# Expert-output scatter of the mixture-of-experts stage: how finished rows are placed into the pair buffer in DRAM

A Trainium2 kernel in raw Bass, reviewed for correctness before it was run.

## The reference

~~~python
import numpy as np
import jax
import jax.numpy as jnp
def _softmax(x, axis=-1):
    return jax.nn.softmax(x, axis=axis)
def _gelu(x):
    return jax.nn.gelu(x, approximate=True)
def _silu(x):
    return jax.nn.silu(x)
def _sigmoid(x):
    return jax.nn.sigmoid(x)
def _layernorm(x, axis=-1, eps=1e-05):
    m = jnp.mean(x, axis=axis, keepdims=True)
    v = jnp.var(x, axis=axis, keepdims=True)
    return (x - m) / jnp.sqrt(v + eps)
def _scatter_add(tgt, idx, src, axis=0):
    return tgt.at[idx].add(src)
def _segment_sum(src, seg, n):
    return jax.ops.segment_sum(src, seg, n)
kernel_name = 'mk_vit_tower_d1_tok_img768_r4_a4e7ed'
def setup_inputs(seed: int=0):
    np.random.seed(seed)
    _w = jnp.asarray
    def _rec_inputs():
        import jax
        import jax.numpy as jnp
        _rk = jax.random.key(seed)
        x = -0.000596345 + 1.00056 * jax.random.normal(jax.random.fold_in(_rk, 1), (16, 3, 64, 64), jnp.float32)
        return x
    x = _rec_inputs()
    def _L0_tok_setup():
        import jax, jax.numpy as jnp
        import numpy as np
        B = 16
        IMG = 64
        CH = 3
        EMBED = 64
        GP = 16
        PRE = [1, 2, 4]
        N_LEVELS = 3
        FUSED = EMBED * N_LEVELS
        def hilbert_flat_indices(n):
            t = np.arange(n * n, dtype=np.int64)
            x = np.zeros(n * n, dtype=np.int64)
            y = np.zeros(n * n, dtype=np.int64)
            s = 1
            while s < n:
                rx = 1 & t // 2
                ry = 1 & (t ^ rx)
                swap = ry == 0
                flip = swap & (rx == 1)
                x = np.where(flip, s - 1 - x, x)
                y = np.where(flip, s - 1 - y, y)
                x2 = np.where(swap, y, x)
                y2 = np.where(swap, x, y)
                x, y = (x2, y2)
                x = x + s * rx
                y = y + s * ry
                t = t // 4
                s *= 2
            return y * n + x
        def _level(x, idx, W, b, p, gp):
            Bsz, C, H, _ = x.shape
            h = H // p
            t = x.reshape(Bsz, C, h, p, h, p).transpose(0, 2, 4, 3, 5, 1).reshape(Bsz, h * h, p * p * C)
            t = t[:, idx]
            t = t.reshape(Bsz, h * h // gp, gp * p * p * C)
            return t @ W.T + b
        def _interp_linear(x, n_out):
            L = x.shape[1]
            pos = (jnp.arange(n_out, dtype=jnp.float32) + 0.5) * (L / n_out) - 0.5
            pos = jnp.clip(pos, 0.0, L - 1)
            i0 = jnp.floor(pos).astype(jnp.int32)
            i1 = jnp.minimum(i0 + 1, L - 1)
            w = (pos - i0).astype(x.dtype)
            return x[:, i0] * (1.0 - w)[None, :, None] + x[:, i1] * w[None, :, None]
        key = jax.random.key(seed)
        ks = jax.random.split(key, 9)
        inp = {'x': jax.random.normal(ks[0], (B, CH, IMG, IMG), jnp.float32)}
        for i, p in enumerate(PRE):
            din = CH * p * p * GP
            inp[f'W{i}'] = jax.random.normal(ks[1 + 2 * i], (EMBED, din), jnp.float32) * din ** (-0.5)
            inp[f'b{i}'] = jax.random.normal(ks[2 + 2 * i], (EMBED,), jnp.float32) * 0.02
        inp['Wf'] = jax.random.normal(ks[7], (FUSED, FUSED), jnp.float32) * FUSED ** (-0.5)
        inp['bf'] = jax.random.normal(ks[8], (FUSED,), jnp.float32) * 0.02
        for i, p in enumerate(PRE):
            inp[f'idx{i}'] = jnp.asarray(hilbert_flat_indices(IMG // p), jnp.int32)
        return inp
    _L0_tok_all = _L0_tok_setup()
    _L0_tok_in = {k: v for k, v in _L0_tok_all.items() if k in ('W0', 'b0', 'W1', 'b1', 'W2', 'b2', 'Wf', 'bf', 'idx0', 'idx1', 'idx2')}
    del _L0_tok_all
    def _L0_attn_setup():
        import jax, jax.numpy as jnp
        import numpy as np
        EMBED = 192
        HEADS = 12
        HEAD_DIM = EMBED // HEADS
        LN_EPS = 1e-05
        key = jax.random.key(seed)
        k1, k2, k3 = jax.random.split(key, 3)
        B, T = (2, 1024)
        x = jax.random.normal(k1, (B, T, EMBED), dtype=jnp.float32)
        w_qkv = jax.random.normal(k2, (EMBED, 3 * EMBED), dtype=jnp.float32) * EMBED ** (-0.5)
        w_out = jax.random.normal(k3, (EMBED, EMBED), dtype=jnp.float32) * EMBED ** (-0.5)
        b_out = jnp.zeros((EMBED,), dtype=jnp.float32)
        ln_g = jnp.ones((EMBED,), dtype=jnp.float32)
        ln_b = jnp.zeros((EMBED,), dtype=jnp.float32)
        return {'x': x, 'w_qkv': w_qkv, 'w_out': w_out, 'b_out': b_out, 'ln_g': ln_g, 'ln_b': ln_b}
    _L0_attn_all = _L0_attn_setup()
    _L0_attn_in = {k: v for k, v in _L0_attn_all.items() if k in ('w_qkv', 'w_out', 'b_out', 'ln_g', 'ln_b')}
    del _L0_attn_all
    def _L0_ffn_setup():
        import jax, jax.numpy as jnp
        import numpy as np
        D_MODEL = 192
        N_EXPERTS = 16
        TOP_K = 2
        D_FF = 4 * D_MODEL
        B, L = (4, 512)
        key = jax.random.key(seed)
        ks = jax.random.split(key, 6)
        s_in = 1.0 / np.sqrt(D_MODEL)
        s_ff = 1.0 / np.sqrt(D_FF)
        x = jax.random.normal(ks[0], (B, L, D_MODEL), dtype=jnp.float32)
        Wr = jax.random.uniform(ks[1], (N_EXPERTS, D_MODEL), jnp.float32, -s_in, s_in)
        W1 = jax.random.uniform(ks[2], (N_EXPERTS, D_MODEL, D_FF), jnp.float32, -s_in, s_in)
        b1 = jax.random.uniform(ks[3], (N_EXPERTS, D_FF), jnp.float32, -s_in, s_in)
        W2 = jax.random.uniform(ks[4], (N_EXPERTS, D_FF, D_MODEL), jnp.float32, -s_ff, s_ff)
        b2 = jax.random.uniform(ks[5], (N_EXPERTS, D_MODEL), jnp.float32, -s_ff, s_ff)
        return {'x': x, 'Wr': Wr, 'W1': W1, 'b1': b1, 'W2': W2, 'b2': b2}
    _L0_ffn_all = _L0_ffn_setup()
    _L0_ffn_in = {k: v for k, v in _L0_ffn_all.items() if k in ('Wr', 'W1', 'b1', 'W2', 'b2')}
    del _L0_ffn_all
    return {'x': x, 'L0_tok_W0': _L0_tok_in['W0'], 'L0_tok_b0': _L0_tok_in['b0'], 'L0_tok_W1': _L0_tok_in['W1'], 'L0_tok_b1': _L0_tok_in['b1'], 'L0_tok_W2': _L0_tok_in['W2'], 'L0_tok_b2': _L0_tok_in['b2'], 'L0_tok_Wf': _L0_tok_in['Wf'], 'L0_tok_bf': _L0_tok_in['bf'], 'L0_tok_idx0': _L0_tok_in['idx0'], 'L0_tok_idx1': _L0_tok_in['idx1'], 'L0_tok_idx2': _L0_tok_in['idx2'], 'L0_attn_w_qkv': _L0_attn_in['w_qkv'], 'L0_attn_w_out': _L0_attn_in['w_out'], 'L0_attn_b_out': _L0_attn_in['b_out'], 'L0_attn_ln_g': _L0_attn_in['ln_g'], 'L0_attn_ln_b': _L0_attn_in['ln_b'], 'L0_ffn_Wr': _L0_ffn_in['Wr'], 'L0_ffn_W1': _L0_ffn_in['W1'], 'L0_ffn_b1': _L0_ffn_in['b1'], 'L0_ffn_W2': _L0_ffn_in['W2'], 'L0_ffn_b2': _L0_ffn_in['b2']}
def reference(x, L0_tok_W0, L0_tok_b0, L0_tok_W1, L0_tok_b1, L0_tok_W2, L0_tok_b2, L0_tok_Wf, L0_tok_bf, L0_tok_idx0, L0_tok_idx1, L0_tok_idx2, L0_attn_w_qkv, L0_attn_w_out, L0_attn_b_out, L0_attn_ln_g, L0_attn_ln_b, L0_ffn_Wr, L0_ffn_W1, L0_ffn_b1, L0_ffn_W2, L0_ffn_b2):
    import jax
    import jax.numpy as jnp
    def _L0_tok_ref(x, W0, b0, W1, b1, W2, b2, Wf, bf, idx0, idx1, idx2):
        import jax, jax.numpy as jnp
        import numpy as np
        B = 16
        IMG = 64
        CH = 3
        EMBED = 64
        GP = 16
        PRE = [1, 2, 4]
        N_LEVELS = 3
        FUSED = EMBED * N_LEVELS
        def hilbert_flat_indices(n):
            t = np.arange(n * n, dtype=np.int64)
            x = np.zeros(n * n, dtype=np.int64)
            y = np.zeros(n * n, dtype=np.int64)
            s = 1
            while s < n:
                rx = 1 & t // 2
                ry = 1 & (t ^ rx)
                swap = ry == 0
                flip = swap & (rx == 1)
                x = np.where(flip, s - 1 - x, x)
                y = np.where(flip, s - 1 - y, y)
                x2 = np.where(swap, y, x)
                y2 = np.where(swap, x, y)
                x, y = (x2, y2)
                x = x + s * rx
                y = y + s * ry
                t = t // 4
                s *= 2
            return y * n + x
        def _level(x, idx, W, b, p, gp):
            Bsz, C, H, _ = x.shape
            h = H // p
            t = x.reshape(Bsz, C, h, p, h, p).transpose(0, 2, 4, 3, 5, 1).reshape(Bsz, h * h, p * p * C)
            t = t[:, idx]
            t = t.reshape(Bsz, h * h // gp, gp * p * p * C)
            return t @ W.T + b
        def _interp_linear(x, n_out):
            L = x.shape[1]
            pos = (jnp.arange(n_out, dtype=jnp.float32) + 0.5) * (L / n_out) - 0.5
            pos = jnp.clip(pos, 0.0, L - 1)
            i0 = jnp.floor(pos).astype(jnp.int32)
            i1 = jnp.minimum(i0 + 1, L - 1)
            w = (pos - i0).astype(x.dtype)
            return x[:, i0] * (1.0 - w)[None, :, None] + x[:, i1] * w[None, :, None]
        Ws = [(idx0, W0, b0, PRE[0]), (idx1, W1, b1, PRE[1]), (idx2, W2, b2, PRE[2])]
        outs = [_level(x, idx, W, b, p, GP) for idx, W, b, p in Ws]
        n_tokens = outs[0].shape[1]
        outs = [outs[0]] + [_interp_linear(o, n_tokens) for o in outs[1:]]
        y = jnp.concatenate(outs, axis=-1)
        return y @ Wf.T + bf
    def _L0_attn_ref(x, w_qkv, w_out, b_out, ln_g, ln_b):
        import jax, jax.numpy as jnp
        import numpy as np
        EMBED = 192
        HEADS = 12
        HEAD_DIM = EMBED // HEADS
        LN_EPS = 1e-05
        B, T, E = x.shape
        qkv = jnp.einsum('bte,ef->btf', x, w_qkv)
        q, k, v = jnp.split(qkv, 3, axis=-1)
        def split_heads(t):
            return t.reshape(B, T, HEADS, HEAD_DIM).transpose(0, 2, 1, 3)
        q, k, v = map(split_heads, (q, k, v))
        scores = jnp.einsum('bhtd,bhsd->bhts', q, k) / jnp.sqrt(jnp.float32(HEAD_DIM))
        attn = jax.nn.softmax(scores, axis=-1)
        out = jnp.einsum('bhts,bhsd->bhtd', attn, v)
        out = out.transpose(0, 2, 1, 3).reshape(B, T, E)
        y = jnp.einsum('bte,ef->btf', out, w_out) + b_out
        mu = jnp.mean(y, axis=-1, keepdims=True)
        var = jnp.var(y, axis=-1, keepdims=True)
        y = (y - mu) * jax.lax.rsqrt(var + LN_EPS) * ln_g + ln_b
        return y
    def _L0_ffn_ref(x, Wr, W1, b1, W2, b2):
        import jax, jax.numpy as jnp
        import numpy as np
        D_MODEL = 192
        N_EXPERTS = 16
        TOP_K = 2
        D_FF = 4 * D_MODEL
        B, L = (4, 512)
        logits = jnp.einsum('bld,ed->ble', x, Wr)
        probs = jax.nn.softmax(logits, axis=-1)
        top_p, top_idx = jax.lax.top_k(probs, TOP_K)
        gating = jnp.sum(jax.nn.one_hot(top_idx, N_EXPERTS, dtype=probs.dtype) * top_p[..., None], axis=-2)
        gate_e = jnp.moveaxis(gating, -1, 0)
        def step(y, params):
            W1e, b1e, W2e, b2e, ge = params
            h = jax.nn.gelu(jnp.einsum('bld,df->blf', x, W1e) + b1e, approximate=False)
            out = jnp.einsum('blf,fd->bld', h, W2e) + b2e
            return (y + ge[..., None] * out, None)
        y0 = jnp.zeros_like(x)
        y, _ = jax.lax.scan(step, y0, (W1, b1, W2, b2, gate_e))
        return x + y
    h = _L0_tok_ref(x, L0_tok_W0, L0_tok_b0, L0_tok_W1, L0_tok_b1, L0_tok_W2, L0_tok_b2, L0_tok_Wf, L0_tok_bf, L0_tok_idx0, L0_tok_idx1, L0_tok_idx2)
    h = h + _L0_attn_ref(_layernorm(h, axis=-1), L0_attn_w_qkv, L0_attn_w_out, L0_attn_b_out, L0_attn_ln_g, L0_attn_ln_b)
    h = h + _L0_ffn_ref(_layernorm(h, axis=-1), L0_ffn_Wr, L0_ffn_W1, L0_ffn_b1, L0_ffn_W2, L0_ffn_b2)
    return h
_drawn_inputs = setup_inputs
def setup_inputs(seed=0):
    import zlib
    import numpy as np
    out = dict(_drawn_inputs(seed))
    spreads = {'L0_attn_b_out': (0.0, 0.1), 'L0_attn_ln_g': (1.0, 0.2), 'L0_attn_ln_b': (0.0, 0.1)}
    factors = {'L0_ffn_Wr': 3.468,
     'L0_ffn_W1': 3.513,
     'L0_ffn_b1': 8.0,
     'L0_ffn_W2': 3.254,
     'L0_ffn_b2': 8.0}
    for name, (base, spread) in spreads.items():
        noise = np.random.default_rng([zlib.crc32(name.encode()), seed]).standard_normal(out[name].shape)
        drawn = base * np.exp(spread * noise) if base else spread * noise
        out[name] = jnp.asarray(drawn.astype(out[name].dtype))
    for name, factor in factors.items():
        out[name] = (out[name] * factor).astype(out[name].dtype)
    return out
~~~

## The kernel before

This version passed the check below.

Parts that the change does not touch are left out, as marked.

~~~python
import concourse.bass as bass
from concourse import mybir
from contextlib import ExitStack
def vit_tower(nc, x0, x1, x2, w0t, w1t, w2t, b012, wft, bf, idx0, idx1, idx2, w_qkv, w_out, b_out, ln_g, ln_b,
              wrt, ew1, eb1, ew2, eb2, c_ident, c_tri, c_interp1, c_interp2, c_iota, out):
    fp32, bf16, i32, u32 = mybir.dt.float32, mybir.dt.bfloat16, mybir.dt.int32, mybir.dt.uint32
    ALU, ACT, AX = mybir.AluOpType, mybir.ActivationFunctionType, mybir.AxisListType
    ds = bass.ds
    P = 128
    B, T, E = out.shape
    TT = T // P
    NT = B * TT
    GP = 16
    C0, C1, C2 = (a.shape[1] // B for a in (x0, x1, x2))
    T1, T2 = idx1.shape[0] // GP, idx2.shape[0] // GP
    EM = w0t.shape[1]
    KH = E // 2
    HD, HEADS = 16, E // 16
    U, HU = 4, HEADS // 4
    HH = HEADS // 2
    G, GU = HEADS // 4, 4
    TURN, READY = (1, 0, 3, 2), (2, 4, 4)
    NPART = 3
    QPART, KPART = (0, 1, 2, 0, 1, 0), (0, 0, 0, 1, 1, 2)
    KS = len(QPART) * HD
    KM = KS + NPART
    X0, X1, X2 = GP * C0, GP * C1, GP * C2
    QC = 2 * E // P
    STAGE = (slice(0, 2), slice(2, QC))
    RUNS = {0: ((0, 0, P), (1, 0, E - P), (1, E - P, P)), 1: ((2, 0, P),)}
# ... lines 31 to 33 left out
    NE, _, FF = ew1.shape
    FC = FF // P
    TOPK = 2
    PAIRS = TOPK * NT
    NTILE = PAIRS + NE - 1
    SEG = P + NT * P
    RW, PR = E + 16, 16
    OFF = 2 * NT * P + P + 2 * P * PR
    EPS = 1e-5
    SCALE = 1.0 / HD ** 0.5
    slot_d = nc.dram_tensor("slot_rows", (NE * SEG + P * PR, RW), fp32).ap()
    g1_d = nc.dram_tensor("level1_patches", (idx1.shape[0], x1.shape[1]), fp32).ap()
    g2_d = nc.dram_tensor("level2_patches", (idx2.shape[0], x2.shape[1]), fp32).ap()
    o2_d = nc.dram_tensor("level2_rows", (B * T2, E), fp32).ap()
    qk_d = nc.dram_tensor("qk_parts", (2, 2, NPART, E, T), bf16).ap()
    KR, HC = E - P, FC // 2
    w1c_d = nc.dram_tensor("up_rest", (NE, P, FF // 2), fp32).ap()
    NW = 3
    NTOK, FIRST = NT * P, NT * P + P
    pair_d = nc.dram_tensor("pair_rows", (2 * OFF, E), fp32).ap()
    ctx = ExitStack()
    with ctx:
        def sb(name, shape, dt=fp32):
            return ctx.enter_context(nc.sbuf_tensor(name, shape, dt))
        def ps(name, shape):
            return ctx.enter_context(nc.psum_tensor(name, shape, fp32))
        def sem(name):
            return ctx.enter_context(nc.semaphore(name))
# ... lines 62 to 215 left out
        NB = 4
        xt = [late([P, RW]) for b in range(NB)]
        t_dst = late([P, NTILE], i32)
        xtT = [late([P, 2, P]) for p in range(2)]
        after_onehot = carve(pixels, n_pixels)
        hT = [after_onehot([P, FF]) for p in range(2)]
        ysum = [late([P, E]) for b in range(NB)]
        CT, NC = 4, NT // 4
        end = carve(shared, n_shared)
        pair0, pair1 = end([P, NT, E]), end([P, NT, E])
        BK = ps("BK", [P, 8, 512])
        S, ST, M0, M1 = BK[:, 0:HU, :], BK[:, HU:2 * HU, :], BK[:, 6, :], BK[:, 7, :]
        H = [[BK[:, 2 * p + c // HC, c % HC * P:(c % HC + 1) * P] for c in range(FC)] for p in range(2)]
        XT = [BK[:, 4 + p, :] for p in range(2)]
        Y = [BK[:, 6 + p, 0:E] for p in range(2)]
# ... lines 231 to 241 left out
        N_QK = 16 * (NPART + len(KPART))
        n_const = 16 * 19
        block = ctx.enter_context(nc.Block())
        LAST = B - 1
        def over_images(eng, step, low, high, first, drain=None):
            def present(i):
                return lambda d: 0 <= i + d < B
# ... lines 249 to 266 left out
        def moe_loads(sp):
# ... lines 268 to 279 left out
            def rows(t):
                at = sp.value_load(rowi[0:1, t:t + 1], min_val=0, max_val=NE * SEG + P * PR - P)
                if t == 0:
                    for p in range(2):
                        sp.wait_ge(s[f"st_id{p}"], 16 * TOPK * TT * B // 2 + 16)
                wait_prev(sp, s["m_xT"], t - NB + 1)
                sp.dma_start(xt[t % NB][:, :], slot_d[ds(at, P), :]).then_inc(s[f"m_x{t % NB}"], 16)
            def chosen(t):
                e = sp.value_load(tab[0:1, t:t + 1], min_val=0, max_val=NE - 1)
# ... lines 289 to 304 left out
                sp.dma_start(b2b[w][:, :], eb2[ds(e, 1), :].rearrange("a d -> (a d)").partition_broadcast(P),
                             cond=new) \
                    .then_inc(s[f"m_b{w}"], 16)
            before = chosen(0)
            rows(0)
            rows(1)
            first(0, *before)
            for t in range(1, NTILE):
                now = chosen(t)
                first(t, *now)
                if t + 1 < NTILE:
                    rows(t + 1)
                second(t - 1, *before)
                before = now
            second(NTILE - 1, *before)
            for b in range(NB):
                sp.wait_ge(s[f"m_sc{b}"], 16 * ((NTILE - b + NB - 1) // NB))
            for c in range(NC):
                at = slice(c * CT, (c + 1) * CT)
                for dst, row in ((pair0, 0), (pair1, FIRST)):
                    sp.dma_start(dst[:, at, :], pair_d[row:row + NTOK, :].rearrange("(p t) e -> p t e", t=NT)[:, at, :]) \
                        .then_inc(s[f"ld_p{c}"], 16)
            for c in range(NC):
                sp.wait_ge(s["c_out"], c + 1)
                sp.dma_start(out.rearrange("b (t p) e -> p (b t) e", p=P)[:, c * CT:(c + 1) * CT, :],
                             hr[:, c * CT:(c + 1) * CT, :]).then_inc(s["out_done"], 16)
            sp.wait_ge(s["out_done"], 16 * NC)
        def moe_tensor(pe):
            pe.wait_ge(s["dve_cnt"], B)
            nc.tensor.matmul(M1[:, 0:NE], ones16[:, :], cum[:, B % 2, 0, :], start=True, stop=True).then_inc(s["pe_tot"], 1)
            pe.wait_ge(s["r_diagd"], 3)
            nc.tensor.matmul(BK[:, 0, 0:3 * P], ones[:, :], r_diag[:, :, :].rearrange("p k t -> p (k t)"),
                             start=True, stop=True).then_inc(s["pe_row"], 1)
            pe.wait_ge(s["ld_b1"], 16)
            pe.wait_ge(s["r_hot"], 1)
            for c in range(FC):
                last = nc.tensor.matmul(BK[:, 1, c * NTILE:(c + 1) * NTILE], b1r[:, c * P:(c + 1) * P], b1e[:, :],
                                        start=True, stop=True)
            last.then_inc(s["pe_b1"], 1)
            pe.wait_ge(s["dve_b1"], 1)
            def rows_T(t):
                p, r = t % 2, t % NB
                pe.wait_ge(s[f"m_x{r}"], 16 * (t // NB) + 16)
                wait_prev(pe, s["m_xT"], t - 1)
                nc.tensor.matmul(XT[p][:, 0:P], xt[r][:, 0:P], ident[:, :], start=True, stop=True, is_transpose=True)
                nc.tensor.matmul(XT[p][0:KR, P:2 * P], xt[r][:, P:E], ident[:, :],
                                 start=True, stop=True, is_transpose=True).then_inc(s["m_tr"], 1)
            def up(t):
                p, w = t % 2, t % NW
                pe.wait_ge(s["m_xT"], t + 1)
                pe.wait_ge(s[f"m_wa{w}"], 32 * (t // NW) + 64)
                wait_prev(pe, s["m_gelu"], t - 1)
                for c in range(FC):
                    nc.tensor.matmul(H[p][c], w1a[w][:, c * P:(c + 1) * P], xtT[p][:, 0, :],
                                     start=(c % HC == 0), stop=False, skip_group_check=True)
                for c in range(HC):
                    for h in range(2):
                        k = slice(h * KR, (h + 1) * KR)
                        last = nc.tensor.matmul(H[p][h * HC + c], w1c[w][k, c * P:(c + 1) * P], xtT[p][k, 1, :],
                                                start=False, stop=True, skip_group_check=True)
                last.then_inc(s["m_s1"], 1)
            def down(t):
                p, w = t % 2, t % NW
                pe.wait_ge(s["m_gelu"], t + 1)
                pe.wait_ge(s[f"m_wb{w}"], 16 * (t // NW) + 32)
                wait_prev(pe, s["m_y"], t - 1)
                for c in range(FC):
                    last = nc.tensor.matmul(Y[p], hT[p][:, c * P:(c + 1) * P], w2b[w][:, c, :],
                                            start=(c == 0), stop=(c == FC - 1))
                last.then_inc(s["m_s2"], 1)
            rows_T(0)
            up(0)
            rows_T(1)
            for t in range(1, NTILE):
                up(t)
                if t + 1 < NTILE:
                    rows_T(t + 1)
                down(t - 1)
            down(NTILE - 1)
        def moe_scalar(act):
            nc.scalar.activation(warm[:, :], epsc[:, 0:1], ACT.Gelu)
            act.wait_ge(s["dve_b1"], 1)
            for t in range(NTILE):
                p = t % 2
                act.wait_ge(s["m_s1"], t + 1)
                wait_prev(act, s["m_s2"], t - 1)
                for c in range(FC):
                    last = nc.scalar.activation(hT[p][:, c * P:(c + 1) * P], H[p][c], ACT.Gelu, bias=b1t[:, c, t:t + 1])
                last.then_inc(s["m_gelu"], 1)
        def moe_vector(dve):
            done = [0]
            def then(ins):
                done[0] += 1
                ins.then_inc(s["r_dve"], 1)
                dve.wait_ge(s["r_dve"], done[0])
            V = nc.vector
            dve.wait_ge(s["pe_tot"], 1)
            V.tensor_scalar(tot[:, 0:NE], M1[:, 0:NE], float(-P), None, ALU.add)
            then(V.tensor_scalar(r_ci[:, :], M1[:, 0:NE], -1.0, None, ALU.add))
            then(V.tensor_scalar(r_ti[:, :], r_ci[:, :], P.bit_length() - 1, None, ALU.arith_shift_right))
            then(V.tensor_copy(r_te[0][:, :], r_ti[:, :]))
            c, d, sh = 0, 1, 1
            while sh < NE:
                V.tensor_copy(r_te[d][:, 0:sh], r_te[c][:, 0:sh])
                then(V.tensor_tensor(r_te[d][:, sh:NE], r_te[c][:, sh:NE], r_te[c][:, 0:NE - sh], ALU.add))
                c, d, sh = d, c, 2 * sh
            ends = r_te[c]
            then(V.tensor_scalar(r_le[:, :], ends[:, :], pid[:, 0:1], None, ALU.is_le))
            V.tensor_tensor(r_st[:, :], r_le[:, :], ends[:, :], ALU.mult)
            then(V.tensor_reduce(r_e[:, :], r_le[:, :], AX.X, ALU.add))
            V.tensor_reduce(r_s[:, :], r_st[:, :], AX.X, ALU.max)
            then(V.tensor_scalar(r_oh[:, :], iota[:, 0:NE + 1], r_e[:, 0:1], None, ALU.is_equal))
            V.tensor_tensor(r_x4[:, 0:1], pid[:, :], r_s[:, :], ALU.subtract)
            then(V.tensor_tensor(r_oh[:, :], r_oh[:, :], tot[:, :], ALU.mult))
            V.tensor_scalar(r_x4[:, 1:2], r_x4[:, 0:1], float(P), float(P), ALU.mult, ALU.add)
            then(V.tensor_reduce(r_t[:, :], r_oh[:, :], AX.X, ALU.add))
            then(V.tensor_tensor(r_t[:, :], r_t[:, :], r_x4[:, 1:2], ALU.min))
            V.tensor_tensor(r_x4[:, 2:3], r_x4[:, 1:2], r_t[:, :], ALU.subtract)
            V.scalar_tensor_tensor(r_x4[:, 3:4], r_e[:, :], float(SEG), r_t[:, :], ALU.mult, ALU.add)
            then(V.tensor_scalar(r_e[:, :], r_e[:, :], float(NE - 1), None, ALU.min))
            V.tensor_scalar(r_diag[:, 0, :], ident[:, :], r_e[:, 0:1], None, ALU.mult).then_inc(s["r_diagd"], 1)
            V.tensor_scalar(r_diag[:, 1, :], ident[:, :], r_x4[:, 3:4], None, ALU.mult).then_inc(s["r_diagd"], 1)
            V.tensor_scalar(r_diag[:, 2, :], ident[:, :], r_x4[:, 2:3], None, ALU.mult).then_inc(s["r_diagd"], 1)
            dve.wait_ge(s["pe_row"], 1)
            r_tf, r_at, r_dup = (BK[:, 0, k * P:k * P + NTILE] for k in range(3))
            V.tensor_copy(rowi[:, :], r_at)
            V.tensor_scalar(r_new[:, 0:NW], BK[:, 0, 0:NW], 0.0, None, ALU.not_equal)
            V.tensor_copy(r_tfs[:, :], r_tf)
            then(V.tensor_copy(tab[:, :], r_tf))
            V.tensor_tensor(r_new[:, NW:NTILE], r_tfs[:, NW:NTILE], r_tfs[:, 0:NTILE - NW], ALU.not_equal) \
                .then_inc(s["r_tab"], 1)
            V.tensor_scalar(b1e[:, :], r_tfs[0:NE, :], pid[0:NE, 0:1], None, ALU.is_equal).then_inc(s["r_hot"], 1)
            V.tensor_scalar(offm[:, :], r_dup, pid[:, 0:1], float(OFF), ALU.is_gt, ALU.mult)
            dve.wait_ge(s["pe_b1"], 1)
            V.tensor_copy(b1t[:, :, :], BK[:, 1, 0:FC * NTILE].rearrange("p (c t) -> p c t", t=NTILE)) \
                .then_inc(s["dve_b1"], 1)
            def rows_T(t):
                p = t % 2
                dve.wait_ge(s["m_tr"], t + 1)
                V.tensor_tensor(t_dst[:, t:t + 1], xt[t % NB][:, E:E + 1], offm[:, t:t + 1], ALU.add)
                wait_prev(dve, s["m_s1"], t - 1)
                V.tensor_copy(xtT[p][:, 0, :], XT[p][:, 0:P])
                V.tensor_copy(xtT[p][0:KR, 1, :], XT[p][0:KR, P:2 * P])
                V.tensor_copy(xtT[p][KR:P, 1, :], XT[p][0:KR, P:2 * P]).then_inc(s["m_xT"], 1)
            def biased(t):
                p, w, r = t % 2, t % NW, t % NB
                dve.wait_ge(s["m_s2"], t + 1)
                dve.wait_ge(s[f"m_b{w}"], 16 * (t // NW) + 32)
                wait_prev(dve, s[f"m_sc{r}"], 16 * (t // NB))
                V.tensor_tensor(ysum[r][:, :], Y[p], b2b[w][:, :], ALU.add).then_inc(s["m_y"], 1)
            for t in range(3):
                rows_T(t)
            for t in range(NTILE):
                biased(t)
                if t + 3 < NTILE:
                    rows_T(t + 3)
                if t == 4:
                    then(V.tensor_reduce(r_sum[:, :], ex[:, :, 0:NE], AX.X, ALU.add))
                if t == 5:
                    then(V.reciprocal(r_gate[0], r_sum[:, :]))
                    then(V.tensor_tensor(r_gate[1], ex[:, :, NE + 1], r_gate[0], ALU.mult))
            dve.wait_ge(s["pool_r"], B)
            for c in range(NC):
                dve.wait_ge(s[f"ld_p{c}"], 32)
                for k, rows in ((0, pair0), (1, pair1)):
                    for t in range(c * CT, (c + 1) * CT):
                        last = V.scalar_tensor_tensor(hr[:, t, :], rows[:, t, :], r_gate[k][:, t:t + 1], hr[:, t, :],
                                                      ALU.mult, ALU.add)
                    last.then_inc(s["c_out" if k else "c_first"], 1)
                    if k == 0:
                        dve.wait_ge(s["c_first"], c + 1)
        def moe_gpsimd(pool):
            def place(t):
                pool.wait_ge(s["m_y"], t + 1)
                nc.gpsimd.indirect_dma_start(pair_d, bass.IndirectOffsetOnAxis(t_dst[:, t:t + 1], 0),
                                             ysum[t % NB][:, :], None).then_inc(s[f"m_sc{t % NB}"], 16)
            for t in range(NTILE):
                place(t)
        @block.sync
        def _(sp):
            sp.dma_start(i0[:, :, :], idx0.rearrange("(c p g) -> p c g", c=TT, g=GP)).then_inc(s["ld_idx0"], 16)
            sp.dma_start(i2[:, :], idx2.rearrange("(p c) -> p c", p=P)).then_inc(s["ld_idx2"], 16)
            sp.dma_start(i1[:, :], idx1.rearrange("(p c) -> p c", p=P)).then_inc(s["ld_idx1"], 16)
            consts = [
                (ident[:, :], c_ident), (tri[:, :], c_tri), (iota[:, :], c_iota),
                (w0s[:, :], w0t),
                (w1s[:, :, :], w1t.rearrange("(c p) e -> p c e", p=KH)),
                (w2s[:, :, :], w2t.rearrange("(c p) e -> p c e", p=P)),
                *((bcol[:, l:l + 1], b012[l * EM:(l + 1) * EM, :]) for l in range(3)),
                (wf[:, :, :], wft.rearrange("(l e) n -> e l n", l=3)),
                (bf_b[:, :], bf.rearrange("a n -> (a n)").partition_broadcast(P)),
                (hl[X0:X0 + T2, :], c_interp2), (hl[X0 + T2:P, :], c_interp1),
                (wqkv[:, :, :], w_qkv.rearrange("(c p) n -> p c n", p=KH)),
                (wo[0:KH, :, :], w_out.rearrange("(c p) n -> p c n", p=KH)),
                (wo[KH:KH + 1, 1, :], b_out.rearrange("(a n) -> a n", a=1)),
                (wr[:, :, :], wrt.rearrange("(c p) n -> p c n", p=KH)),
                (lng_b[:, :], ln_g.partition_broadcast(P)),
                (lnb_b[:, :], ln_b.partition_broadcast(P)),
            ]
            for dst, src in consts:
                sp.dma_start(dst, src).then_inc(s["ld_const"], 16)
            sp.dma_start(b1r[:, :], eb1).then_inc(s["ld_b1"], 16)
            def a_mx(m, p, v):
                sp.wait_ge(s["act_nmT"], 2 * m + v + 1)
                sp.dma_start(qs[p][KS:KM, v * HH:(v + 1) * HH, :], nmT[:, v, :]).then_inc(s[f"ld_mx{v}"], 16)
            def st_qk(n, p, which):
                apart(sp)
                sp.wait_ge(s["pool_k3" if which else "pool_q3"], n + 1)
                for c, lo, hi in RUNS[which]:
                    at, w = (c * P + lo) % E, (c * P + lo) // E
                    sp.dma_start(qk_d[p, w][:, at:at + hi - lo, :].rearrange("b r t -> r b t"), qk[lo:hi, :, c, :]) \
                        .then_inc(s[f"st_q{'B' if which else 'A'}{p}"], 16)
            def ld_qk(n, p, which):
                m = half(n, p)
                wait_prev(sp, s["pe_st"], U * (n - 1))
                sp.wait_ge(s[f"st_qA{p}"], 48 * m + 48)
                if which:
                    sp.wait_ge(s[f"st_qB{p}"], 16 * m + 16)
                src = qk_d[p, which]
                if which:
                    for at, part in enumerate(KPART):
                        sp.dma_start(ks[p][at * HD:(at + 1) * HD, :, :],
                                     src[part].rearrange("(d h) t -> d h t", d=HD)).then_inc(s[f"ld_qk{p}"], 16)
                    return
                at = 0
                for nq in range(NPART, 0, -1):
                    sp.dma_start(qs[p][at * HD:(at + nq) * HD, :, :],
                                 src[0:nq].rearrange("b (d h) t -> b d h t", d=HD)).then_inc(s[f"ld_qk{p}"], 16)
                    at += nq
            def st_up(e):
                for h in range(2):
                    sp.dma_start(w1c_d[ds(e, 1), h * KR:(h + 1) * KR, :].rearrange("a k f -> (a k) f"),
                                 ew1[ds(e, 1), P:E, h * (FF // 2):(h + 1) * (FF // 2)].rearrange("a k f -> (a k) f")) \
                        .then_inc(s["st_w1c"], 16)
            def step(i, p, on):
                q = 1 - p
                if on(1):
                    st_qk(i + 1, q, 0)
                    st_qk(i + 1, q, 1)
                    ld_qk(i + 1, q, 0)
                if on(0):
                    a_mx(i, p, 0)
                if on(1):
                    ld_qk(i + 1, q, 1)
                if on(0):
                    a_mx(i, p, 1)
                if on(1):
                    st_up(i + 1)
            rows = g2_d.rearrange("(t g) (b c) -> b t g c", g=GP, c=C2)
            def ld_x2(lo, hi):
                for b in range(lo, hi):
                    at = b % B2 * T2
                    sp.dma_start(x2r[at:at + T2, b // B2, :].rearrange("t (g c) -> t g c", c=C2), rows[b]) \
                        .then_inc(s["ld_x2"], 16)
            sp.wait_ge(s["ga2"], 16 * (T2 * GP // P))
            sp.dma_start(g2_d.rearrange("(p c) n -> p c n", p=P), g2[:, :, :]).then_inc(s["st_g2"], 16)
            sp.wait_ge(s["st_g2"], 16)
            ld_x2(0, B // 4)
            sp.wait_ge(s["ga1"], 16 * (T1 * GP // P))
            sp.dma_start(g1_d.rearrange("(p c) n -> p c n", p=P), g1r[:, :, :]).then_inc(s["st_g1"], 16)
            ld_x2(B // 4, B // 2)
            sp.wait_ge(s["st_g1"], 16)
            sp.dma_start(g1[:, :, :], g1_d.rearrange("(t g) n -> t g n", g=GP)).then_inc(s["ld_g1"], 16)
            ld_x2(B // 2, B)
            sp.wait_ge(s["dve_o2"], 1)
            sp.dma_start(o2_d.rearrange("(k q) e -> q k e", q=P), o2s[:, :, :]).then_inc(s["st_o2"], 16)
            sp.wait_ge(s["st_o2"], 16)
            sp.wait_ge(s["dve_g1"], 1)
            sp.dma_start(hrow[X0:X0 + T2, :, :], o2_d.rearrange("(b t) e -> t b e", t=T2)).then_inc(s["ld_o2"], 16)
            assert NE == B
            over_images(sp, step, 0, 1, 3)
            moe_loads(sp)
        @block.tensor
        def _(pe):
            pe.wait_ge(s["ld_const"], n_const)
            pe.wait_ge(s["dve_init"], 3)
            def transpose(dst, src, n):
                return nc.tensor.matmul(dst, src, ident[0:n, 0:n], start=True, stop=True, is_transpose=True)
            def fold():
                flat = BK[:, 0:2, :].rearrange("p b n -> p (b n)")
                for c in range(NX2):
                    transpose(flat[0:EM, c * P:(c + 1) * P], w2s[:, c, :], P)
                for c in range(NX1):
                    transpose(flat[0:EM, X2 + c * KH:X2 + (c + 1) * KH], w1s[:, c, :], KH)
                transpose(flat[0:EM, X2 + X1:X2 + X1 + X0], w0s[:, :], X0).then_inc(s["pe_wT"], 1)
                pe.wait_ge(s["act_wT"], 1)
                for c in range(NX2):
                    nc.tensor.matmul(BK[:, 2 + c // 2, c % 2 * E:(c % 2 + 1) * E], wT[:, c * P:(c + 1) * P], wf[:, 2, :],
                                     start=True, stop=True)
                for c in range(NX1):
                    at = X2 + c * KH
                    nc.tensor.matmul(BK[0:KH, 5, c * E:(c + 1) * E], wT[:, at:at + KH], wf[:, 1, :], start=True, stop=True)
                nc.tensor.matmul(BK[0:X0, 6, 0:E], wT[:, X2 + X1:X2 + X1 + X0], wf[:, 0, :], start=True, stop=True)
                pe.wait_ge(s["dve_b"], 1)
                for l in range(3):
                    last = nc.tensor.matmul(BK[:, 6, E:2 * E], brep[:, l, :], wf[:, l, :], start=(l == 0), stop=(l == 2))
                last.then_inc(s["pe_wf"], 1)
            def level2():
                pe.wait_ge(s["ld_x2"], 16 * B)
                pe.wait_ge(s["act_wf"], 1)
                for k in range(B // B2):
                    for c in range(NX2):
                        at = k * NX2 + c
                        last = transpose(BK[:, at // 4, at % 4 * P:(at % 4 + 1) * P], x2r[:, k, c * P:(c + 1) * P], P)
                last.then_inc(s["pe_x2T_"], 1)
                pe.wait_ge(s["dve_wf"], 1)
                pe.wait_ge(s["dve_g1"], 1)
                for b in range(B):
                    for c in range(NX1):
                        at = b * NX1 + c
                        last = transpose(BK[0:KH, 3 + at // 8, at % 8 * T1:(at % 8 + 1) * T1],
                                         g1t[:, b, c * KH:(c + 1) * KH], T1)
                last.then_inc(s["pe_x1T_"], 1)
                pe.wait_ge(s["act_x2T_"], 1)
                for k in range(B // B2):
                    for c in range(NX2):
                        last = nc.tensor.matmul(BK[:, 7, k * E:(k + 1) * E], x2Ts[:, k, c, :], w2f[:, c, :],
                                                start=(c == 0), stop=(c == NX2 - 1))
                last.then_inc(s["pe_o2"], 1)
            def level1():
                pe.wait_ge(s["act_x1T_"], 1)
                pe.wait_ge(s["dve_o2"], 1)
                for b in range(B):
                    for c in range(NX1):
                        last = nc.tensor.matmul(BK[P - T1:P, b // 2, b % 2 * E:(b % 2 + 1) * E], x1Ts[:, b, c, :],
                                                w1f[:, c, :], start=(c == 0), stop=(c == NX1 - 1))
                    if b % 2:
                        last.then_inc(s["pe_o1"], 1)
                pe.wait_ge(s["act_o1"], B // 2)
                pe.wait_ge(s["dve_wf"], 2)
                pe.wait_ge(s["ld_o2"], 16)
            def f_xT(n):
                for c in range(TT):
                    last = transpose(M0[0:X0, c * P:(c + 1) * P], xs0[:, c, :, :].rearrange("p g c -> p (g c)"), P)
                last.then_inc(s["pe_xT"], 1)
            def f_h(n):
                pe.wait_ge(s["act_xT"], n + 1)
                for c in range(TT):
                    last = nc.tensor.matmul(M0[:, c * E:(c + 1) * E], hl[:, c * P:(c + 1) * P],
                                            hrow[:, ds(n, 1), :].rearrange("p a e -> p (a e)"), start=True, stop=True)
                last.then_inc(s["pe_h"], 1)
            def f_x1T(n):
                pe.wait_ge(s["dve_x1"], n + 1)
                for c in range(2):
                    for t in range(TT):
                        last = transpose(M0[0:KH, (c * TT + t) * P:(c * TT + t + 1) * P],
                                         xn1[:, t, c * KH:(c + 1) * KH], P)
                last.then_inc(s["pe_x1T"], 1)
            def f_qk(n, p, which, free, done):
                pe.wait_ge(free, n + 1)
                for c in range(QC)[STAGE[which]]:
# ... lines 656 to 1055 left out
        def _(dve):
# ... lines 1057 to 1069 left out
            for l in range(3):
                last = nc.vector.tensor_scalar(brep[:, l, :], ones[0:EM, :], bcol[:, l:l + 1], None, ALU.mult)
            last.then_inc(s["dve_b"], 1)
            nc.vector.tensor_copy(tri16[:, :], tri[:, :])
            nc.vector.tensor_scalar(wqkv[:, :, 0:E], wqkv[:, :, 0:E], SCALE, None, ALU.mult)
            nc.vector.tensor_copy(ident16[:, :], ident[:, :]).then_inc(s["dve_init"], 1)
            dve.wait_ge(s["pool_init"], 5)
# ... lines 1077 to 1083 left out
            dve.wait_ge(s["pe_wf"], 1)
            nc.vector.tensor_tensor(hbias[:, :], BK[:, 6, E:2 * E], bf_b[:, :], ALU.add)
            nc.vector.tensor_copy(w0f[:, :], BK[0:X0, 6, 0:E]).then_inc(s["dve_wf"], 1)
            dve.wait_ge(s["ld_g1"], 16)
# ... lines 1088 to 1094 left out
            nc.vector.tensor_tensor(o2s[:, :, :], BK[:, 7, 0:2 * E].rearrange("p (k e) -> p k e", e=E),
                                    hbias[:, :].unsqueeze(1).to_broadcast([P, B // B2, E]), ALU.add) \
                .then_inc(s["dve_o2"], 1)
            def norm_stats(src, st, mv, done_st, done_mv, n):
# ... lines 1099 to 1185 left out
            def b_count(j, p):
# ... lines 1187 to 1192 left out
                dve.wait_ge(s["dve_pick"], 5 * j + 3)
                nc.vector.tensor_tensor(cnt[:, :, :], hot[:, 0, :, :], hot[:, 1, :, :], ALU.add).then_inc(s["dve_pick"], 1)
                dve.wait_ge(s["dve_pick"], 5 * j + 4)
                nc.vector.tensor_tensor(cum[:, p, 1, :], cum[:, p, 0, :], cnt[:, 0, :], ALU.add).then_inc(s["dve_pick"], 1)
                dve.wait_ge(s["dve_pick"], 5 * j + 5)
                nc.vector.tensor_tensor(cum[:, 1 - p, 0, :], cum[:, p, 1, :], cnt[:, 1, :], ALU.add) \
                    .then_inc(s["dve_cnt"], 1)
            def b_adr(j, p):
# ... lines 1201 to 1205 left out
                dve.wait_ge(s["dve_pr"], j + 1)
                nc.vector.tensor_reduce(rks[:, :, :], prod[:, :, :, :], AX.X, ALU.add).then_inc(s["dve_adr"], 1)
                dve.wait_ge(s[f"st_id{p}"], 16 * TOPK * TT * half(j, p) + 16)
                dve.wait_ge(s["dve_adr"], 2 * j + 1)
                nc.vector.scalar_tensor_tensor(adr[p][:, :, :], ix[:, :, 0:TOPK].rearrange("p t k -> p k t"), float(SEG),
                                               rks[:, :, :], ALU.mult, ALU.add).then_inc(s["dve_adr"], 1)
            def step(i, p, on):
                q = 1 - p
# ... lines 1214 to 1253 left out
            def ln_own(j):
# ... lines 1255 to 1260 left out
                nc.vector.tensor_tensor(yl[:, :, :], yg[:, :, :], lnb_b[:, :].unsqueeze(1).to_broadcast([P, TT, E]),
                                        ALU.add).then_inc(s["dve_ln"], 1)
                dve.wait_ge(s["dve_ln"], 2)
                nc.vector.tensor_tensor(hj, hj, yl[:, :, :], ALU.add).then_inc(s["dve_ln"], 1)
            def drain():
                j, k, l, m = LAST, LAST - 1, LAST - 2, LAST - 3
# ... lines 1267 to 1309 left out
        def _(pool):
# ... lines 1311 to 1323 left out
            for c in range(T2 * GP // P):
                nc.gpsimd.indirect_dma_start(g2[:, c, :], None, x2,
                                             bass.IndirectOffsetOnAxis(i2[:, c:c + 1], 0)).then_inc(s["ga2"], 16)
            pool.wait_ge(s["ld_idx1"], 16)
            for c in range(T1 * GP // P):
                nc.gpsimd.indirect_dma_start(g1r[:, c, :], None, x1,
                                             bass.IndirectOffsetOnAxis(i1[:, c:c + 1], 0)).then_inc(s["ga1"], 16)
            pool.wait_ge(s["ld_idx0"], 16)
            for c in range(TT):
                for g in range(GP):
                    nc.gpsimd.indirect_dma_start(g0[:, c, g, :], None, x0,
                                                 bass.IndirectOffsetOnAxis(i0[:, c, g:g + 1], 0)) \
                        .then_inc(s["ga0"], 16)
# ... lines 1337 to 1343 left out
            def rsqrt(rs, mv, var, ready, free, added, done, n):
                pool.wait_ge(ready, n + 1)
                wait_prev(pool, free, n)
                nc.gpsimd.tensor_tensor(var[:, :], mv[:, :, 1], epsc[:, :], ALU.add).then_inc(added, 1)
                pool.wait_ge(added, n + 1)
                nc.gpsimd.tensor_tensor(rs[:, :], var[:, :], mhalf[:, :], ALU.pow).then_inc(done, 1)
# ... lines 1350 to 1366 left out
            def ln(j):
# ... lines 1368 to 1372 left out
                nc.gpsimd.tensor_tensor(yl[:, :, :], yg[:, :, :], lnb_b[:, :].unsqueeze(1).to_broadcast([P, TT, E]),
                                        ALU.add).then_inc(s["pool_ln"], 1)
                pool.wait_ge(s["pool_ln"], 2 * j + 2)
                nc.gpsimd.tensor_tensor(hj, hj, yl[:, :, :], ALU.add).then_inc(s["pool_h2"], 1)
                apart(pool)
                pool.wait_ge(s["pool_h2"], j + 1)
            def res(j):
                hj = hr[:, ds(TT * j, TT), :]
                apart(pool)
                pool.wait_ge(s["dve_x2"], j + 1)
                nc.gpsimd.tensor_tensor(hj, hj, x2c[:, :, :], ALU.add).then_inc(s["pool_r"], 1)
            def b_vid(j, p):
                pool.wait_ge(s[f"st_id{p}"], 16 * TOPK * TT * half(j, p) + 16)
                pool.wait_ge(s["dve_adr"], 2 * j + 2)
                pool.wait_ge(s["act_xc"], j + 1)
                nc.gpsimd.tensor_tensor(xr[p][:, :, :, E], xr[p][:, :, :, E], step4[:, :, :], ALU.add).then_inc(s["pool_vid"], 1)
            def b_place(j, p, k, t):
                apart(pool)
                pool.wait_ge(s["pool_vid"], j + 1)
                nc.gpsimd.indirect_dma_start(slot_d, bass.IndirectOffsetOnAxis(adr[p][:, k, t:t + 1], 0),
                                             xr[p][:, t, k, :], None).then_inc(s[f"st_id{p}"], 16)
            def step(i, p, on):
                if on(1):
# ... lines 1396 to 1476 left out
def kernel(**inputs):
# ... lines 1478 to 1483 left out
    B, C, H, _ = x.shape
    T, P = 256, 128
# ... lines 1486 to 1492 left out
    arrays = {
        "x0": patches(1), "x1": patches(2), "x2": patches(4),
        "w0t": a[k + "W0"].T, "w1t": a[k + "W1"].T, "w2t": a[k + "W2"].T,
        "b012": np.concatenate([a[k + "b0"], a[k + "b1"], a[k + "b2"]])[:, None],
        "wft": a[k + "Wf"].T, "bf": a[k + "bf"][None, :],
        "idx0": a[k + "idx0"], "idx1": a[k + "idx1"], "idx2": a[k + "idx2"],
        "w_qkv": w_qkv, "w_out": a["L0_attn_w_out"], "b_out": a["L0_attn_b_out"],
# ... lines 1500 to 1504 left out
        "c_iota": np.tile(np.arange(P, dtype=np.float32), (P, 1)),
# ... lines 1506 to 1508 left out
    args = [nc.dram_tensor(n, v.shape, mybir.dt.from_np(v.dtype), kind="ExternalInput").ap()
            for n, v in arrays.items()]
    args.append(nc.dram_tensor("out", (B, T, 192), mybir.dt.float32, kind="ExternalOutput").ap())
# ... lines 1512 to 1515 left out
~~~

## The change

Each 128-row expert tile ends as `ysum`, and GpSimd scatters its rows by index into `pair_rows`, one row per (token, choice). The change makes that scatter an accumulating DMA (`compute_op=ALU.add`), so a row's contribution is added to its destination instead of replacing it. Tile count, index column, staging buffers and completion semaphores stay as they were. The combine step still loads the rows of both choices from the buffer and applies the two gates.

~~~diff
--- before.py
+++ after.py
@@ -476,9 +476,9 @@
         def moe_gpsimd(pool):
             def place(t):
                 pool.wait_ge(s["m_y"], t + 1)
                 nc.gpsimd.indirect_dma_start(pair_d, bass.IndirectOffsetOnAxis(t_dst[:, t:t + 1], 0),
-                                             ysum[t % NB][:, :], None).then_inc(s[f"m_sc{t % NB}"], 16)
+                                             ysum[t % NB][:, :], None, compute_op=ALU.add).then_inc(s[f"m_sc{t % NB}"], 16)
             for t in range(NTILE):
                 place(t)
         @block.sync
         def _(sp):
~~~

## The check

The check is the build for the chip, then a run in the instruction-level simulator with its race detector on. The run must end, and the outputs must be finite and agree with the reference within bounds. The ways it can end:

A. it passes
B. a data race: two accesses to the same memory (SBUF, PSUM or DRAM) that nothing orders, a PSUM bank conflict among them
C. a semaphore race: a wait that different increments can meet, or an increment or clear that is not ordered with a wait and can change what the wait sees
D. deadlock or hang: instructions wait on each other for ever, whether the build finds the cycle, the simulator stops, or the run times out
E. NaN or inf turns up in an output or on the way
F. wrong values: finite, but they differ from the reference by more than the check allows
G. a read of memory that was never written or still holds another tile's data, or an access out of bounds
H. the build refuses the kernel: no space, an operand or instruction that the hardware rules do not allow, or a check of the builder such as low-precision accumulation
I. the chip stops the program with an error

## The review, before the run

Only `place(t)` changes. A plain scatter never looks at its destination. With `compute_op=ALU.add` the DMA reads `pair_d`, adds `ysum` and writes back, so the old contents of `pair_d` become an input.

**Contents of `pair_d` (least trusted).** It is created by `nc.dram_tensor("pair_rows", (2 * OFF, E), fp32)`, an internal scratch tensor with no input data.
- The code shown touches it in two places: the scatter in `place`, and the load into `pair0`/`pair1` in `moe_loads`.
- Nothing shown writes zeros to it, and the earlier version needed none.
- With NT = 32, P = 128 and PR = 16: NTOK = 4096, FIRST = 4224, OFF = 8192 + 128 + 4096 = 12416, so there are 24832 rows.
- The combine reads rows 0..4095 and 4224..8319. By the index scheme each is written exactly once, so the only add to each such row lands on bytes never written.
- The simulator holds NaN there, and NaN + y = NaN.
- Those rows go to `pair0`/`pair1`, then `V.scalar_tensor_tensor(hr..., rows..., r_gate...)`, then `out`. A finite gate cannot remove NaN.
- Only a zero fill in an omitted line would rescue this. A fill would also need ordering before the first `place`, whose only visible wait is `m_y`.

**Duplicate destinations.** An accumulate would double a row scattered twice.
- The last tile of an expert is pulled back by `ALU.min` against `tot` and overlaps the tile before it.
- Repeated rows are moved by `offm`, `ALU.is_gt, ALU.mult` with `float(OFF)`, into the upper half, which nobody reads.
- Spare rows fit in 8320..12415, which is 2·P·PR = 4096 rows.
- There are at most 15 surplus tiles, since NTILE = 64 + 15 = 79 and at least 64 are real.
- On zeroed memory the add would equal the store, so doubling is not the fault.

**Races among scatters.** The Trainium skill's "DMA: Bandwidth & Descriptors" says an accumulate's read and write are not atomic against other accesses to the same bytes, and that repeated indices within one DMA lose additions. Real destinations are disjoint across the 79 DMAs, so in-flight neighbours should not meet. The plain scatters overlapped in the same way before.

**Scatter to combine.** `moe_loads` waits `16 * ((NTILE - b + NB - 1) // NB)` on each `m_sc{b}`: 20 DMAs for b = 0, 1, 2 and 19 for b = 3, 79 in all. Each DMA still increments by 16, so the loads cannot overtake a scatter.

**`ysum` reuse.** `biased(t)` calls `wait_prev(dve, s[f"m_sc{r}"], 16 * (t // NB))` before refilling slot r, and `place` waits `m_y >= t + 1`. Unchanged and sound.

**`t_dst`.** Column t is written in `rows_T(t)`, before `biased(t)` on the same engine, and each tile has its own column. GpSimd sees it after `m_y`.

**Build rules.** The same skill page allows per-element accumulate only on the GpSimd path. This DMA is issued from `nc.gpsimd`, and source and destination are both fp32, so no cast is involved. An indirect scatter with accumulate-add is a known form, so refusal is unlikely.

**PSUM and PE.** `BK` banks, start/stop flags and `m_s1`, `m_s2`, `m_tr` counts are untouched.

**Deadlock.** No wait was added or removed, and completion still posts 16.

**Numerics.** Adding to exact zero would cost nothing. Finite wrong values would need finite leftovers in scratch, which the simulator does not provide.

The main uncertainty is naming. The cause is a read of never-written DRAM. The simulator fills such bytes with NaN, so the fault should show as non-finite values, either at the accumulating DMA or when the combine uses the rows.

Chances: A 7%, B 4%, C 1%, D 1%, E 63%, F 3%, G 17%, H 3%, I 1%.

Forecast: E.

## The result

The version produced NaN or inf.

~~~text
NonfiniteError: pair_rows has 98304 nan elements, 100%
~~~

## The repair

A later version passed the same check. Against the failing version:

~~~diff
--- before.py
+++ after.py
@@ -471,19 +471,19 @@
                         last = V.scalar_tensor_tensor(hr[:, t, :], rows[:, t, :], r_gate[k][:, t:t + 1], hr[:, t, :],
                                                       ALU.mult, ALU.add)
                     last.then_inc(s["c_out" if k else "c_first"], 1)
                     if k == 0:
                         dve.wait_ge(s["c_first"], c + 1)
         def moe_gpsimd(pool):
             def place(t):
                 pool.wait_ge(s["m_y"], t + 1)
                 nc.gpsimd.indirect_dma_start(pair_d, bass.IndirectOffsetOnAxis(t_dst[:, t:t + 1], 0),
-                                             ysum[t % NB][:, :], None, compute_op=ALU.add).then_inc(s[f"m_sc{t % NB}"], 16)
+                                             ysum[t % NB][:, :], None).then_inc(s[f"m_sc{t % NB}"], 16)
             for t in range(NTILE):
                 place(t)
         @block.sync
         def _(sp):
             sp.dma_start(i0[:, :, :], idx0.rearrange("(c p g) -> p c g", c=TT, g=GP)).then_inc(s["ld_idx0"], 16)
             sp.dma_start(i2[:, :], idx2.rearrange("(p c) -> p c", p=P)).then_inc(s["ld_idx2"], 16)
             sp.dma_start(i1[:, :], idx1.rearrange("(p c) -> p c", p=P)).then_inc(s["ld_idx1"], 16)
             consts = [
                 (ident[:, :], c_ident), (tri[:, :], c_tri), (iota[:, :], c_iota),
@@ -547,18 +547,20 @@
                 if on(1):
                     ld_qk(i + 1, q, 1)
                 if on(0):
                     a_mx(i, p, 1)
                 if on(1):
                     st_up(i + 1)
             rows = g2_d.rearrange("(t g) (b c) -> b t g c", g=GP, c=C2)
             def ld_x2(lo, hi):
                 for b in range(lo, hi):
+                    if b and b % (B // 4) == 0:
+                        sp.wait_ge(s["ld_x2"], 16 * b)
                     at = b % B2 * T2
                     sp.dma_start(x2r[at:at + T2, b // B2, :].rearrange("t (g c) -> t g c", c=C2), rows[b]) \
                         .then_inc(s["ld_x2"], 16)
             sp.wait_ge(s["ga2"], 16 * (T2 * GP // P))
             sp.dma_start(g2_d.rearrange("(p c) n -> p c n", p=P), g2[:, :, :]).then_inc(s["st_g2"], 16)
             sp.wait_ge(s["st_g2"], 16)
             ld_x2(0, B // 4)
             sp.wait_ge(s["ga1"], 16 * (T1 * GP // P))
             sp.dma_start(g1_d.rearrange("(p c) n -> p c n", p=P), g1r[:, :, :]).then_inc(s["st_g1"], 16)
~~~

## Which parts matter

Each of these was run through the same check:

- only the part of the repair at lines 480 to 480 (from `ysum[t % NB][:, :], None, compute_op=ALU.add).then_inc(s[f"m_sc{t % NB`) of the failing version: passed the check
- only the part of the repair at lines 556 to 556 (from `at = b % B2 * T2`) of the failing version: produced NaN or inf, as before

## Why

The fault is the added argument in `place`: `ysum[t % NB][:, :], None, compute_op=ALU.add)`. A plain scatter overwrites its destination row, so what `pair_d` held before does not matter. With the add, each row becomes old contents plus `ysum`, so `pair_d` must already hold zeros.

Nothing printed puts zeros there. `pair_d` is scratch made by `nc.dram_tensor("pair_rows", (2 * OFF, E), fp32)`. The printed code has two accesses to it: the scatter in `place`, and the chunk loads in `moe_loads`. The simulator fills memory never written with NaN, and NaN plus a finite row is NaN.

Order of events:
- `biased(t)` writes `ysum`, and `place(t)` scatters it after `m_y` reaches `t + 1`. The destination rows are NaN before the add and NaN after it.
- `moe_loads` waits for all the scatters through `m_sc{b}`.
- It then loads `pair_d[row:row + NTOK, :].rearrange("(p t) e -> p t e", t=NT)[:, at, :]` in chunks of `CT` = 4.

The count in the message fits such a load. With B = 16, T = 256 and P = 128, TT is 2 and NT is 32. One chunk load reads 128 × 4 × 192 = 98304 elements, exactly the number reported. One scatter tile is 128 × 192 = 24576 elements. The whole tensor is 24832 × 192 = 4767744, so the 100% cannot refer to all of `pair_rows`. The message therefore points to a chunk load whose every element is NaN. Which chunk, and whether it was for `pair0` or `pair1`, is not shown.

That every element is NaN also fits. The earlier version passes with finite outputs, so the plain scatter does reach every row that is read. The rows are not missed; they are poisoned.

**The repair.** Dropping `compute_op=ALU.add` at line 480 removes the fault. That part alone passed the check. It is a cure and not a silencing: the destination is no longer an input, and each row that is read takes its value from the scatter.

The other part, the wait `sp.wait_ge(s["ld_x2"], 16 * b)` inside `ld_x2`, has nothing to do with this fault. It pauses the level-2 patch loads at b = 4, 8 and 12, long before the expert stage, and touches neither `pair_d` nor `ysum`. Alone, it gave NaN or inf as before. What it is good for is not shown, since line 480 alone passes without it.

**Not settled.** Zeroing the rows of `pair_d` that are scattered to, with the first `place` waiting for that fill, should also give right results if each row that is read is named exactly once; not run. The runs show that every such row is written at least once. They do not show that none is written twice, because a repeated plain write of the same values to a row leaves the same result, while a repeated add does not.

## On a chip

It could do harm on a chip too: the Trainium skill's "DMA: Bandwidth & Descriptors" says an accumulating DMA reads its destination and writes it later, so whatever bytes the scratch tensor held would be added to the expert outputs. What a fresh DRAM scratch tensor holds on a chip is not shown, so the result could be NaN, finite but wrong, or right by luck if the bytes happened to be zero and no row that is read is added to twice.

## The review in hindsight

The forecast was right in both cause and letter. The deciding step was to ask what the new mode reads that the old one did not: "the old contents of `pair_d` become an input", followed by a search for a writer of zeros that found none. It also weighed the rival explanations of doubled rows, racing scatters and changed semaphore counts, and found none of them pressing.

One thing was left open: at which access the fault would be reported, which the printed code alone does not settle. The review said the fault would show "either at the accumulating DMA or when the combine uses the rows". The sizes of the two accesses to `pair_rows` differ: 24576 elements for one scatter and 98304 for one chunk load. Working them out beforehand would have let the message be matched to its access at once.

"By the index scheme each is written exactly once" was stated more firmly than the printed lines allow, though the forecast did not depend on it: one add onto NaN is enough.

## What to carry to other kernels

When a store becomes an accumulate, its destination becomes an input. Look for the line that gives it an initial value and for the wait that orders that line before the first add; scratch that was only ever overwritten often has neither. When a message gives an element count, compare it with the size of each access to the named tensor to narrow down which one met the bad data.
